# A change to a kernel

A Trainium2 kernel in raw Bass. Each change is traced through the code before it is run; then its result is given, and at the end why.

## The inputs

From the reference program:

~~~python
kernel_name = 'mk_audio_tower_d2_tok_aud1d256_r4_42f6e2'
~~~

The reference program's inputs, by name, type and shape:

~~~text
x: float32 [16, 4096]
L0_attn_Q: float32 [8, 32, 64]
L0_attn_K: float32 [8, 32, 64]
L0_attn_VO: float32 [8, 64, 64]
L0_ffn_gate_w: float32 [64, 16]
L0_ffn_gate_b: float32 [16]
L0_ffn_w1: float32 [16, 64, 128]
L0_ffn_b1: float32 [16, 128]
L0_ffn_w2: float32 [16, 128, 64]
L0_ffn_b2: float32 [16, 64]
L0_ffn_gamma: float32 [64]
L0_ffn_beta: float32 [64]
L1_attn_Wqk: float32 [128, 64]
L1_attn_Wv: float32 [64, 64]
L1_attn_Wpos: float32 [8, 3]
L1_attn_bpos: float32 [8]
L1_attn_Wproj: float32 [64, 64]
L1_attn_bproj: float32 [64]
L1_attn_gating: float32 [8]
L1_ffn_router_w: float32 [8, 64]
L1_ffn_w1: float32 [8, 64, 64]
L1_ffn_b1: float32 [8, 64]
L1_ffn_w2: float32 [8, 64, 64]
L1_ffn_b2: float32 [8, 64]
~~~

## The kernel

This version passes the check below. Parts that the changes do not touch are left out, as marked.

~~~python
from contextlib import ExitStack
import numpy as np
import concourse.bass as bass
from concourse import mybir
ALU = mybir.AluOpType
ACT = mybir.ActivationFunctionType
AX = mybir.AxisListType
F32 = mybir.dt.float32
F32R = mybir.dt.float32r
BF16 = mybir.dt.bfloat16
U32 = mybir.dt.uint32
P = 128
B, SIG = 16, 4096
# ... lines 14 to 28 left out
H = 8
PAIRS = H // 2
# ... lines 31 to 35 left out
HS = D // H + 1
ROWS = 6 * (D // H)
# ... lines 38 to 58 left out
def tower(nc, x, taps, consts, w_raw, gate_b0, w1_01, b1_0, w2_0, b2_0, gamma,
          split_sel, wpos, wproj, bproj, b1_1, w2_1, b2_1, out):
    with ExitStack() as ctx:
        def sb(name, shape, dt=F32):
            return ctx.enter_context(nc.sbuf_tensor(name, shape, dt))
        ps = ctx.enter_context(nc.psum_tensor("ps", [P, 8, 512], F32))
        res = sb("res", [P, NT, D])
        vall = sb("vall", [P, 2, H, B, D // H])
# ... lines 67 to 72 left out
        small = sb("small", [P, 4 + H])
        rowsc = sb("rowsc", [P, 3, NT])
        w64 = sb("w64", [P, 3, W64], BF16)
        selqk = sb("selqk", [P, H, 3, P], BF16)
        pexp = sb("pexp", [P, 2, H, 256])
        pmax = sb("pmax", [P, 2, H])
        psum = sb("psum", [P, 2, H])
        wps = sb("wps", [P, P])
        bprojb = sb("bprojb", [P, D])
        gb = sb("gb", [P, 2, D])
        posw = sb("posw", [P, 5, H])
# ... lines 84 to 103 left out
        ident = cst[:, o_id:o_id + P]
        cmp = cst[:, o_cmp:o_cmp + 4 * HS]
# ... lines 106 to 120 left out
        def tokens():
# ... lines 122 to 145 left out
            with nc.Block() as block:
                @block.sync
                def _(sp):
# ... lines 149 to 155 left out
                    for dst, src in ((gbs[:], gate_bias), (gates[:], w_raw[:, GATES]),
                                     (wps[0:D, 0:D], wproj), (wps[D:P, D:P], wproj),
# ... lines 158 to 283 left out
                def _(pool):
                    link = chain(pool, "tok_pool")
                    nc.gpsimd.memset(wps[:], 0.0).then_inc(s_wz, 1)
                    link(nc.gpsimd.memset(xab[:, :, B], 0.0))
                    pool.wait_ge(s_cst, 16)
                    link(nc.gpsimd.tensor_copy(ident_b[:], ident))
                    link(nc.gpsimd.tensor_tensor(fold[:], ident[:, 0:D], ident[:, D:P], ALU.add))
                @block.tensor
                def _(pe):
                    def turn(g):
                        for c in range(4):
                            pair = z[:, g // 2, 8 * (g % 2) + 2 * c:8 * (g % 2) + 2 * c + 2].rearrange("p b j -> p (b j)")
                            last = nc.tensor.transpose(ps[:, g, P * c:P * c + P], pair, ident)
# ... lines 297 to 312 left out
        class ColumnParts:
# ... lines 314 to 317 left out
            def turn(self, pe, c):
                if c >= 2:
                    pe.wait_ge(self.s_r, c - 1)
                for k in range(TC):
                    last = nc.tensor.transpose(ps[:, c % 2, P * k:P * k + P], x2[:, TC * c + k].rearrange("p a d -> p (a d)"), ident)
# ... lines 323 to 497 left out
        pos_in = bass.AP(tensor=wpos.tensor, offset=0, ap=[[0, P], [H, 5], [1, H]])
        bproj = bass.AP(tensor=bproj.tensor, offset=0, ap=[[0, P], [1, D]])
        gate_bias = bass.AP(tensor=gate_b0.tensor, offset=0, ap=[[0, P], [1, 16]])
        def attention0_and_experts0():
            scale = D ** -0.5
            QUADS = 2
# ... lines 504 to 509 left out
            q32 = [take_a(512).rearrange("p (g q) -> p g q", g=QUADS) for _ in range(2)]
            k32 = [take_a(512).rearrange("p (g q) -> p g q", g=QUADS) for _ in range(2)]
            e_sb = [take_a(1024).rearrange("p (j t k) -> p j t k", j=2, t=2) for _ in range(4)]
            a_sb = [mid[:, 1024 * n:1024 * n + 1024].rearrange("p (j c q) -> p j c q", j=2, c=2) for n in range(4)]
            val = [take_a(2 * H * D).rearrange("p (c v) -> p c v", c=2) for _ in range(2)]
            xs = [take_a(256).bitcast(BF16).rearrange("p (k q) -> p k q", k=2) for _ in range(2)]
            o_sb = [take_a(256) for _ in range(2)]
# ... lines 517 to 523 left out
            OT = ps[:, 7, 0:2 * D].rearrange("p (t d) -> p t d", t=2)
            s_xs, s_pr, s_out = (sem("L0_" + n) for n in ("xs_ready", "projected", "projection_in_sbuf"))
            s_S, s_mx, s_E, s_inv, s_A, s_AT, s_at = (sem("L0_" + n) for n in (
                "scores", "minus_max", "exps", "inverse_sums", "probabilities", "probabilities_turned", "turned_in_sbuf"))
            s_PV, s_O, s_OT, s_add = (sem("L0_" + n) for n in ("outputs", "outputs_in_sbuf", "outputs_turned", "added"))
# ... lines 529 to 533 left out
            def at(k):
                return (k // QUADS) % 2, k % QUADS
# ... lines 536 to 560 left out
            minus_w = tile(10776, 4 * H).rearrange("p (n h) -> p n h", n=4)
            raw_sel = mid[:, 0:H * 3 * P]
            d2 = big[:, 15872:16384].rearrange("p (t k) -> p t k", t=2)
            zb = small[:, 4:4 + H]
# ... lines 565 to 572 left out
            H1, Y, X, R = (lambda e, j: ps[:, 2 * (e % 2) + j]), (lambda e: ps[:, 4 + e % 2]), ps[:, 6], ps[:, 7]
# ... lines 574 to 577 left out
            with nc.Block() as block:
                @block.tensor
                def _(pe):
                    def columns_of(c):
                        pe.wait_ge(s_xf, c - 1)
                        pe.wait_ge(s_xc, c)
                        for k in range(TC):
                            last = nc.tensor.transpose(X[:, P * k:P * k + P], xf[:, P * k:P * k + P], ident)
# ... lines 586 to 597 left out
                    def weights(c):
# ... lines 599 to 601 left out
                        for k in range(TC):
                            last = nc.tensor.transpose(ROUTE(c, 3)[0:E, P * k:P * k + P], comb[:, k], ident)
# ... lines 604 to 616 left out
                    def second(e, s):
# ... lines 618 to 622 left out
                        for j in range(2):
                            last = nc.tensor.matmul(Y(e)[D * j:D * j + D], w2s[0][:, 2 * e + j], hid[e % 2][j], start=True, stop=True)
# ... lines 625 to 632 left out
                    def duos(c, q):
                        known = isinstance(c, int)
                        for e in range(DUOS):
# ... lines 636 to 642 left out
                            if e == COLUMNS and (not known or c < CH - 2):
                                if known and c == 0:
                                    pe.wait_ge(s_O, B)
# ... lines 646 to 652 left out
                    def project(n, par, i):
# ... lines 654 to 661 left out
                        else:
                            c = n - V0N
                            for m, (kind, start, stop) in enumerate(kinds):
                                last = nc.tensor.matmul(M, xs[par][:, kind, P * c:P * c + P], w64[:, m, V0:V0 + H * D], start=start, stop=stop)
                        last.then_inc(s_pr, 1)
                    def scores(k):
                        par, g = at(k)
                        for tq in range(2):
                            for i in range(4):
                                r = slice(32 * i, 32 * i + 32)
                                last = nc.tensor.matmul(S[:, i, tq], q32[par][r, g, P * tq:P * tq + P], k32[par][r, g], start=True, stop=True)
                        last.then_inc(s_S, 1)
                    def turn(r, R):
                        pe.wait_ge(s_A, R + 1)
                        for j in range(2):
                            if not isinstance(R, int) or R >= 1:
                                pe.wait_ge(s_at, 2 * R - 1 + j)
                            for c in range(2):
                                for tq in range(2):
                                    last = nc.tensor.transpose(AT[:, j, c, P * tq:P * tq + P], e_sb[r % 4][:, j, tq, P * c:P * c + P], ident)
                            last.then_inc(s_AT, 1)
                    def outputs_turn(par):
                        for tq in range(2):
                            last = nc.tensor.matmul(OT[:, tq], o_sb[par][:, P * tq:P * tq + P], fold[:], start=True, stop=True)
                        last.then_inc(s_OT, 1)
# ... lines 687 to 697 left out
                    def slot(j, k, more=True, route=None):
                        N = 2 * QUADS * j + k
# ... lines 700 to 702 left out
                        if more or k < 2 * QUADS - 1:
# ... lines 704 to 712 left out
                        if g == 1 and (not known or b >= 1):
                            pe.wait_ge(s_O, b)
                            pe.wait_ge(s_out, 2 * N + (2 if not more and par == 1 else 6))
                            outputs_turn(1 - par)
# ... lines 717 to 727 left out
                        if g == 0:
                            if not known or N >= 1:
                                pe.wait_ge(s_out, 2 * N + 4)
                                pe.wait_ge(s_O, b)
# ... lines 732 to 740 left out
                    for k in range(2 * QUADS):
                        slot(0, k)
                    with pe.Fori(1, B // 2 - 1) as j:
                        for k in range(2 * QUADS):
                            slot(j, k)
                    for k in range(2 * QUADS - 1):
                        slot(B // 2 - 1, k, False)
                    for c in range(2):
                        pe.wait_ge(s_nx, 2 * c + 2)
                        pe.wait_ge(s_E, 4 * B - 1)
                        for k in range(TC):
                            last = nc.tensor.transpose(ps[:, c, P * k:P * k + P], x2[:, TC * c + k].rearrange("p a d -> p (a d)"), ident)
                        last.then_inc(s_tr, 1)
                    slot(B // 2 - 1, 2 * QUADS - 1, False, route=lambda: logits(0, 0))
                    outputs(2 * 2 * QUADS - 1, 4 * B - 1)
                    hidden(0, 0, 0)
                    pe.wait_ge(s_O, B)
                    pe.wait_ge(s_add, B - 1)
                    outputs_turn((B - 1) % 2)
# ... lines 760 to 770 left out
                def _(act):
# ... lines 772 to 794 left out
                    def pos_exps(h):
                        act.wait_ge(s_pmax, h + 1)
                        for tq in range(2):
                            nc.scalar.activation(pexp[:, tq, h], pexp[:, tq, h], ACT.Exp, scale=-1.0, bias=pmax[:, tq, h:h + 1],
                                                 accum_out=psum[:, tq, h:h + 1]).then_inc(s_pexp, 1)
# ... lines 800 to 829 left out
                    def exps(r, R):
# ... lines 831 to 833 left out
                        for jj in range(2):
                            for tq in range(2):
                                last = nc.scalar.activation(e_sb[r % 4][:, jj, tq, 0:NW], S[:, 2 * (r % 2) + jj, tq, 0:NW], ACT.Exp, scale=-1.0,
                                                            bias=minus[r % 4][:, jj, tq:tq + 1], accum_out=total[r % 4][:, jj, tq:tq + 1])
                        last.then_inc(s_E, 1)
                    def o_out(b, par):
                        act.wait_ge(s_PV, 2 * QUADS * (b + 1))
                        if not isinstance(b, int) or b >= 2:
                            act.wait_ge(s_OT, b - 1)
                        nc.scalar.activation(o_sb[par], O[:, par], ACT.Copy).then_inc(s_O, 1)
                    def slot(j, k, more=True, then=None):
                        N = 2 * QUADS * j + k
# ... lines 846 to 848 left out
                        if (not known or N >= 1) and (more or (par, g) in ((0, 0), (0, 1))):
                            if g == 1 and (not known or b >= 1):
                                act.wait_ge(s_PV, 2 * QUADS * b)
# ... lines 852 to 854 left out
                        if more or par == 0:
                            if g == 0 and (not known or b >= 1):
                                act.wait_ge(s_S, 2 * b)
                            if g == 1 and (not known or b >= 1):
                                act.wait_ge(s_PV, 2 * QUADS * b)
                            project_out(*first_of(k), FIRST + 2 * N)
                        if more or k < 2 * QUADS - 1:
# ... lines 862 to 864 left out
                        if more or k < 2 * QUADS - 1:
# ... lines 866 to 876 left out
                    for k in range(2 * QUADS):
                        slot(0, k)
                    with act.Fori(1, B // 2 - 1) as j:
                        for k in range(2 * QUADS):
                            slot(j, k)
                    for k in range(2 * QUADS):
                        slot(B // 2 - 1, k, False, (lambda: columns_first()) if k == 2 * QUADS - 2 else None)
# ... lines 884 to 895 left out
                def _(dve):
# ... lines 897 to 954 left out
                    def duos(c, q):
# ... lines 956 to 960 left out
                        for e in range(DUOS):
# ... lines 962 to 968 left out
                            nc.vector.scalar_tensor_tensor(out=acc[q] if e == 0 else part[e % 2], in0=Y(e), scalar=b2s[:, e:e + 1], in1=cb[e % RING],
# ... lines 970 to 992 left out
                    def add(b):
                        dve.wait_ge(s_OT, b + 1)
                        rs = res[:, span(2 * b, 2)]
                        nc.vector.tensor_tensor(rs, rs, OT, ALU.add).then_inc(s_add, 1)
                    def slot(j, k, more=True, route=None):
                        N = 2 * QUADS * j + k
# ... lines 999 to 1001 left out
                        unit = more or k < 2 * QUADS - 1
# ... lines 1003 to 1030 left out
                    for k in range(2 * QUADS):
                        slot(0, k)
                    link.loop(lambda j: [slot(j, k) for k in range(2 * QUADS)], 1, B // 2 - 1, 2 * 2)
                    for k in range(2 * QUADS - 1):
# ... lines 1035 to 1037 left out
                    slot(B // 2 - 1, 2 * QUADS - 1, False, route=lambda: best(0))
# ... lines 1039 to 1056 left out
                def _(pool):
# ... lines 1058 to 1107 left out
                    for b in range(B):
                        for g in range(QUADS):
                            for R in (4 * b + 2 * g, 4 * b + 2 * g + 1):
                                weigh(R, R)
                            if g == 0 and b >= 2:
                                normalise(b - 2)
                            if g == 1 and b + 2 < B:
                                fetch(b + 2, b % 2)
                    normalise(B - 2)
                    normalise(B - 1)
                    e0_link_p = chain(pool, "e0_pool")
                    e0_link_p(nc.gpsimd.tensor_tensor(d2, dist, dist, ALU.mult))
                    e0_link_p(nc.gpsimd.tensor_scalar(minus_w, posw[:, 0:4], -1.0, None, ALU.mult))
                    e0_link_p(nc.gpsimd.tensor_scalar(zb, minus_w[:, 1], 0.0, None, ALU.mult))
                    e0_link_p(nc.gpsimd.tensor_tensor(zb, zb, minus_w[:, 3], ALU.add))
                    pool.wait_ge(own.s_nh, 1)
                    pool.wait_ge(e0_norm.s_nh, 1)
                    for c in range(CH):
                        duos(c)
                    own_root(CH - 1)
                    next_root(CH - 2)
                    next_root(CH - 1)
                @block.sync
                def _(sp):
                    def spread(c, q):
                        known = isinstance(c, int)
                        sp.wait_ge(s_ct, c + 1)
                        there = spread_w[span(c, 1)].rearrange("o e q -> (o e) q")
                        sp.dma_start(there, ct[q][0:E]).then_inc(s_cd, 16)
                        sp.wait_ge(s_cd, 16 * (c + 1))
                        for e in range(DUOS):
                            s = DUOS * c + e
                            if not known or s >= RING:
                                sp.wait_ge(s_m, s - RING + 1)
                            for j in range(2):
                                sp.dma_start(cb[e % RING][D * j:D * j + D], bc(there[2 * e + j:2 * e + j + 1], [D, 512])).then_inc(s_cb[e % RING], 16)
                    spread(0, 0)
                    sp.wait_ge(s_PV, 4 * B)
                    sp.dma_start(raw_sel, split_sel).then_inc(s_sel, 16)
                    spread(1, 1)
                    with sp.Fori(1, CH // 2) as j:
                        spread(2 * j, 0)
                        spread(2 * j + 1, 1)
                    sp.wait_ge(s_sel, 16)
                    for n in range(RING):
                        sp.wait_ge(s_cb[n], 32 * (DUOS // RING * CH))
        v1 = [mid[:, 512 * n:512 * n + 512].rearrange("p (c h s) -> p c h s", c=2, h=H) for n in range(2)]
        posv = mid[:, 1024:1024 + 2048].rearrange("p (t b d) -> p t b d", t=2, b=B)
        omg = mid[:, 5120:5136].rearrange("p (t h) -> p t h", t=2)
        xcol = big[:, 0:4096].rearrange("p (c q) -> p c q", c=CH)
        ct = big[:, 4096:6144].bitcast(BF16).rearrange("p (c q) -> p c q", c=CH)
        mo = big[:, 6144:11264]
        def attention1_and_experts1():
            scale = (D // H) ** -0.5
            QUADS = 2
            pos = [0]
            def take(n, dt=F32):
                a = big[:, pos[0]:pos[0] + n]
                pos[0] += n
                assert pos[0] <= 11264
                return a if dt == F32 else a.bitcast(dt)
            parts = [take(384, BF16).rearrange("p (s q) -> p s q", s=3) for _ in range(2)]
            qs = [take(128, BF16) for _ in range(4)]
            ks = [take(128, BF16) for _ in range(4)]
            qm = [take(128, BF16) for _ in range(2)]
            mhl = [take(128, BF16).rearrange("p (t m) -> p t m", t=2) for _ in range(2)]
            e_sb = [take(1024).rearrange("p (j c q) -> p j c q", j=2, c=2) for _ in range(4)]
            xs = [take(256).bitcast(BF16).rearrange("p (k q) -> p k q", k=2) for _ in range(2)]
            o_sb = [take(512).rearrange("p (g q) -> p g q", g=QUADS) for _ in range(2)]
            rest = [take(256) for _ in range(2)]
            work = take(320)
            mx = [work[:, 4 * n:4 * n + 4].rearrange("p (j t) -> p j t", j=2) for n in range(2)]
            rinv = work[:, 8:24].rearrange("p (t h) -> p t h", t=2)
            rgate = work[:, 24:40].rearrange("p (t h) -> p t h", t=2)
            blend = work[:, 64:64 + 2 * D].rearrange("p (t d) -> p t d", t=2)
            oT_sb = work[:, 192:192 + P]
            zero = work[:, 40:41]
            S = ps[:, 0:2].rearrange("p j (t k) -> p j t k", t=2)
            T = ps[:, 2:4].rearrange("p j (c q) -> p j c q", c=2)
            O = ps[:, 4].rearrange("p (g q) -> p g q", g=QUADS)
# ... lines 1188 to 1196 stand in the diff
            s_T, s_E, s_v, s_PV, s_O = (sem("L1_" + n) for n in ("turned_scores", "exps", "values_padded", "outputs", "outputs_in_sbuf"))
            s_OT, s_otr, s_bl, s_oTp, s_oT, s_y, s_fin = (sem("L1_" + n) for n in (
                "outputs_turned", "turned_outputs_read", "blended", "blend_turned", "blend_in_sbuf", "projected", "added"))
            s_zero = sem("L1_max_zeroed")
            link = chain(nc.vector, "L1_dve")
            norm = TileNorm("L1", link, mid[:, 6096:6144], 2)
            s_nx = sem("L1_next_normed")
            E = 8
            PART = 3 * E
            half = NT // 2
            c3 = mid[:, 3072:3072 + NT * 48].bitcast(BF16).rearrange("p (t r s) -> p t r s", t=NT, r=3)
            small_work = lambda first, n: mid[:, first:first + n * NT].rearrange("p (t e) -> p t e", t=NT)
            lg, comb = small_work(4608, E), small_work(4864, E)
            v8, pick = small_work(5136, E), small_work(5392, E)
            i8, idx = small_work(5648, E).bitcast(U32), small_work(5904, 2)
            wts = mid[:, 5968:5968 + 4 * NT].rearrange("p (e t) -> p e t", e=4)
            hid = [mo[:, 512 * n:512 * n + 512] for n in range(4)]
            wgt = [mo[:, 2048 + 512 * n:2560 + 512 * n] for n in range(4)]
            y_sb = mo[:, 4096:4608]
            yy = mo[:, 4608:4864].rearrange("p (t d) -> p t d", t=TC)
            GROUPS = 2
            X_BANK, LOGIT_BANK, WEIGHT_BANK = (0, 1, 0, 1, 5, 7, 7, 7), (2, 3, 2, 3, 5, 7, 7, 7), (4, 6, 4, 5)
            H1, CB, Y1, YT = (lambda g, n: ps[:, 2 * g + n]), (lambda n: ps[:, 4 + n]), ps[:, 6], ps[:, 7]
            turned_weights = lambda d: ps[0:96, WEIGHT_BANK[d // 2], 256 * (d % 2):256 * (d % 2) + 256].bitcast(BF16)
            s_tr, s_xc, s_lg, s_lc, s_dv, s_ex = (sem("e1_" + n) for n in ("x_turned", "x_columns", "logits", "logits_out", "gap", "gap_exp"))
            s_c3, s_ctp, s_ct, s_pad3 = (sem("e1_" + n) for n in ("weight_parts", "weights_turned", "weights_ready", "weight_parts_zeroed"))
            s_h, s_hid, s_cb, s_wgt, s_w2 = (sem("e1_" + n) for n in ("hidden", "activated", "weights_spread", "weighted", "second_done"))
            s_ysb, s_yt, s_done, s_out = (sem("e1_" + n) for n in ("sum_in_sbuf", "sum_turned", "added", "stored"))
            def at(k):
                return (k // PAIRS) % 2, k % PAIRS
            def head(j):
                return slice(64 * j, 64 * j + 64)
            with nc.Block() as block:
                @block.tensor
                def _(pe):
                    def project(b, par):
                        pe.wait_ge(s_xs, b + 1)
                        if not isinstance(b, int) or b >= 1:
                            pe.wait_ge(s_parts, b)
                        if not isinstance(b, int) or b >= 3:
                            pe.wait_ge(s_otr, b - 2)
                        if not isinstance(b, int) or b >= 4:
                            pe.wait_ge(s_fin, b - 3)
                        for n, kind in enumerate((0, 0, 1)):
                            last = nc.tensor.matmul(QK, w64[:, n, QK1], xs[par][:, kind], start=(n == 0), stop=(n == 2))
                        last.then_inc(s_qkp, 1)
                    def stack(par, p):
                        for n, out_ in enumerate((QS, KS)):
                            for part in range(3):
                                last = nc.tensor.matmul(out_, selqk[:, 2 * p + n, part], parts[par][:, part], start=(part == 0), stop=(part == 2))
                        last.then_inc(s_st, 1)
                    def scores(k):
                        for j in range(2):
                            for tq in range(2):
                                last = nc.tensor.matmul(S[:, j, tq], qs[k % 4][head(j), P * tq:P * tq + P], ks[k % 4][head(j)], start=True, stop=True)
                        last.then_inc(s_S, 1)
                    def turned_scores(k):
                        for j in range(2):
                            for c in range(2):
                                last = nc.tensor.matmul(T[:, j, c], ks[k % 4][head(j), P * c:P * c + P], qm[k % 2][head(j)], start=True, stop=True)
                        last.then_inc(s_T, 1)
                    def outputs(k):
                        par, p = at(k)
                        g = p // 2
                        for c in range(2):
                            n = P - c
                            for i in range(4):
# ... lines 1264 to 1269 stand in the diff
                        par, p = at(k)
                        b = 2 * j + par
                        if "unit" in do:
                            pe.wait_ge(s_q, U + 2)
                            pe.wait_ge(s_k, U + 2)
                            pe.wait_ge(s_max, U + 1)
                            scores(k + 1)
                            if p == 2:
                                pe.wait_ge(s_parts, b + 2)
                            stack(at(k + 2)[0], at(k + 2)[1])
                        if "turned" in do and (not known or U >= 1):
                            pe.wait_ge(s_qm, U)
# ... lines 1282 to 1289 stand in the diff
                        if "tail" in do:
                            if p == 0 and "unit" in do:
                                project(b + 1, (par + 1) % 2)
                            if p == 2 and (not known or b >= 2):
                                pe.wait_ge(s_bl, b - 1)
# ... lines 1295 to 1309 stand in the diff
                                pe.wait_ge(s_v, b + 1)
                            if not known or U >= 5:
                                pe.wait_ge(s_O, PAIRS * j + (k - 3) // 2)
                            outputs(k - 3)
                    project(0, 0)
                    pe.wait_ge(s_parts, 1)
                    stack(0, 0)
                    pe.wait_ge(s_q, 1)
                    pe.wait_ge(s_k, 1)
                    stack(0, 1)
                    scores(0)
                    for k in range(2 * PAIRS):
                        slot(0, k)
                    with pe.Fori(1, B // 2) as j:
                        for k in range(2 * PAIRS):
                            slot(j, k)
                    slot(B // 2, 0, ("turned", "tail"))
                    slot(B // 2, 1, ("pv", "tail"))
                    def x_turn(c):
                        pe.wait_ge(s_nx, 2 * c + 2)
                        if c < 2:
                            pe.wait_ge(s_max, UNITS)
                        elif c < 4:
                            pe.wait_ge(s_xc, c - 1)
                        elif c == 4:
                            pe.wait_ge(s_k, UNITS)
                        elif c == 5:
                            pe.wait_ge(s_qm, UNITS)
                        else:
                            pe.wait_ge(s_lc, c)
                        for k in range(TC):
                            last = nc.tensor.transpose(ps[:, X_BANK[c], P * k:P * k + P], x2[:, TC * c + k].rearrange("p a d -> p (a d)"), ident)
                        last.then_inc(s_tr, 1)
                    def logits(c):
                        pe.wait_ge(s_xc, c + 1)
                        if c < 2:
                            pe.wait_ge(s_E, UNITS)
                        elif c < 4:
                            pe.wait_ge(s_lc, c - 1)
                        for k in range(TC):
                            last = nc.tensor.matmul(ps[:, LOGIT_BANK[c], E * k:E * k + E], xcol[0:D, c, P * k:P * k + P], gates[0:D, ROUTER], start=True, stop=True)
                        last.then_inc(s_lg, 1)
                    def weights(d):
                        pe.wait_ge(s_c3, d // 4 + 1)
                        for k in range(TC):
                            last = nc.tensor.transpose(turned_weights(d)[:, P * k:P * k + P], c3[:, TC * d + k].rearrange("p r s -> p (r s)"), ident_b[:])
                        last.then_inc(s_ctp, 1)
                    def hidden(c, g):
                        s = GROUPS * c + g
                        if s == 0:
                            pe.wait_ge(s_xc, 4)
                        elif s == 1:
                            pe.wait_ge(s_lc, 4)
                        else:
                            pe.wait_ge(s_hid, s - 1)
                        for n in range(2):
                            h = slice(D * n, D * n + D)
                            last = nc.tensor.matmul(H1(g, n), wst[1][h, P * (2 * g + n):P * (2 * g + n) + P], xcol[h, c], start=True, stop=True)
                        last.then_inc(s_h, 1)
                    def spread(c, g):
                        s = GROUPS * c + g
                        pe.wait_ge(s_ct, 2 if s < 2 else 4 if s < 7 else CH)
                        if s == 0:
                            pe.wait_ge(s_lc, 5)
                        if s >= 1:
                            pe.wait_ge(s_wgt, s)
                        for n in range(2):
                            last = nc.tensor.matmul(CB(n), selb[:, 2 * g + n], ct[0:PART, c], start=True, stop=True)
                        last.then_inc(s_cb, 1)
                    def second(c, g):
                        s = GROUPS * c + g
                        if g == 0 and c >= 1:
                            pe.wait_ge(s_ysb, c)
                        pe.wait_ge(s_wgt, s + 1)
                        for n in range(2):
                            last = nc.tensor.matmul(Y1[D * n:D * n + D], w2s[1][:, 2 * g + n], wgt[2 * g + n], start=(g == 0), stop=(g == GROUPS - 1))
                        if g == 0:
                            last = nc.tensor.matmul(Y1[0:D], b2p[:], ct[0:96, c], start=False, stop=False)
                        last.then_inc(s_w2, 1)
                    def sum_turn(c):
# ... lines 1390 to 1399 left out
                    slot(B // 2, 2, ("tail",))
                    logits(0)
                    x_turn(2)
                    slot(B // 2, 3, ("tail",))
# ... lines 1404 to 1408 left out
                    slot(B // 2, 6, ("tail",))
                    x_turn(5)
                    logits(4)
                    slot(B // 2, 7, ("tail",))
                    logits(5)
                    hidden(0, 0)
                    pe.wait_ge(s_O, QUADS * B)
# ... lines 1416 to 1445 left out
                def _(act):
# ... lines 1447 to 1457 left out
                    def slot(j, k, do=("unit", "exp", "o")):
# ... lines 1459 to 1462 left out
                        if "unit" in do:
                            stack_out(U + 2, k + 2)
                        if p % 2 == 0 and (not known or b >= 1) and "o" in do:
                            g = p // 2
                            act.wait_ge(s_PV, QUADS * b - 1 + g)
                            if g == 0 and (not known or b >= 3):
                                act.wait_ge(s_OT, b - 2)
                            nc.scalar.activation(o_sb[(par + 1) % 2][:, g], O[:, g], ACT.Copy).then_inc(s_O, 1)
                        if p == 0 and "unit" in do:
                            high(b + 1, (par + 1) % 2)
                        if "exp" in do and (not known or U >= 1):
# ... lines 1474 to 1477 left out
                        if p == 2 and (not known or b >= 2):
                            act.wait_ge(s_oTp, b - 1)
                            if not known or b >= 3:
                                act.wait_ge(s_y, b - 2)
                            nc.scalar.activation(oT_sb, BT, ACT.Copy).then_inc(s_oT, 1)
# ... lines 1483 to 1540 left out
                def _(dve):
# ... lines 1542 to 1564 left out
                    def slot(j, k, do=("unit",)):
# ... lines 1566 to 1569 left out
                        if "unit" in do:
# ... lines 1571 to 1574 left out
                            nc.vector.tensor_tensor(qm[k % 2], qs[k % 4], MT, ALU.add).then_inc(s_qm, 1)
                            max_parts(U + 1, k + 1)
                        if p == 0 and "unit" in do:
# ... lines 1578 to 1583 left out
                        if p == 3 and (not known or 1 <= b <= B):
                            dve.wait_ge(s_OT, b)
                            link(nc.vector.reciprocal(rinv, by_head[:, :, :, HS - 1]))
# ... lines 1587 to 1589 left out
                            nc.vector.tensor_tensor(blend.rearrange("p t (h d) -> p t h d", h=H), by_head[:, :, :, 0:HS - 1],
                                                    bc(rgate.unsqueeze(3), [P, 2, H, D // H]), ALU.mult).then_inc(s_otr, 1)
                        if p == 3 and (not known or b >= 2):
                            dve.wait_ge(s_y, b - 1)
                            rs = res[:, span(2 * (b - 2), 2)]
                            nc.vector.tensor_tensor(rs, rs, Y, ALU.add).then_inc(s_fin, 1)
# ... lines 1596 to 1693 left out
                def _(pool):
# ... lines 1695 to 1706 left out
                    def pad(b, par):
                        if not isinstance(b, int) or b >= 2:
                            pool.wait_ge(s_PV, QUADS * (b - 1))
                        for c in range(2):
                            last = nc.gpsimd.tensor_copy(v1[par][:, c, :, 0:HS - 1], vall[:, c, :, b])
                        last.then_inc(s_v, 1)
                    def add_pos(b):
                        pool.wait_ge(s_otr, b + 1)
# ... lines 1715 to 1747 left out
                def _(sp):
                    def store(c):
                        sp.wait_ge(s_done, c + 1)
                        for tq in range(2):
                            for first, n in ((0, 112), (112, 16 - tq)):
                                src = res[first:first + n].rearrange("p (b t) d -> p b t d", t=2)
                                sp.dma_start(out[bass.ds(2 * c, 2), P * tq + first:P * tq + first + n].rearrange("b w d -> w b d"),
                                             src[:, bass.ds(2 * c, 2), tq]).then_inc(s_out, 16)
# ... lines 1756 to 1758 left out
        def attention_prep1():
            posT = big[:, 0:4096].rearrange("p (h c q) -> p h c q", h=H, c=2)
# ... lines 1761 to 1768 left out
            with nc.Block() as block:
                @block.tensor
                def _(pe):
                    def pos_turn(h):
                        if h >= 2:
                            pe.wait_ge(s_ptc, h - 1)
                        for n in range(2):
                            for tq in range(2):
                                last = nc.tensor.transpose(ps[:, 4 + h % 2, 256 * n + P * tq:256 * n + P * tq + P], pexp[:, tq, h, P * n:P * n + P], ident)
# ... lines 1778 to 1794 left out
                    def values_turn(h):
# ... lines 1796 to 1798 left out
                        for tq in range(2):
                            last = nc.tensor.transpose(ps[:, 4 + h % 2, P * tq:P * tq + P], pvT[h % 2][:, P * tq:P * tq + P], ident)
# ... lines 1801 to 1807 left out
                    pe.wait_ge(s_ptc, H)
                    pe.wait_ge(s_vo, CH)
                    for h in range(H + 1):
                        if h < H:
# ... lines 1812 to 1815 left out
                def _(act):
# ... lines 1817 to 1822 left out
                    for h in range(H):
# ... lines 1824 to 1828 left out
                def _(dve):
# ... lines 1830 to 1835 left out
                    link(nc.vector.tensor_tensor(pinv, pinv, bc(gt.unsqueeze(1), [P, 2, H]), ALU.mult))
                    link(nc.vector.tensor_tensor(gsum, psum[:], pinv, ALU.mult))
                    link(nc.vector.tensor_tensor(gsum, gsum, bc(st[:, 24:32].unsqueeze(1), [P, 2, H]), ALU.add))
                    link(nc.vector.reciprocal(gsum, gsum))
                    link(nc.vector.tensor_tensor(pinv, pinv, gsum, ALU.mult))
                    link(nc.vector.tensor_tensor(omg, gsum, bc(st[:, 24:32].unsqueeze(1), [P, 2, H]), ALU.mult))
                    for c in range(CH + 3):
# ... lines 1843 to 1846 left out
                        if c >= 3:
                            d = c - 3
                            dve.wait_ge(s_v, d + 1)
                            v = ps[:, 2 + d % 2, 0:TC * D].rearrange("p (b t h d) -> p b t h d", b=2, t=2, h=H)
# ... lines 1851 to 1853 left out
                    for h in range(H):
                        dve.wait_ge(s_pvt, h + 1)
                        shape = [P, 2, B, D // H]
# ... lines 1857 to 1859 left out
                def _(pool):
                    link = chain(pool, "a1_pad")
                    for n in range(2):
                        link(nc.gpsimd.memset(v1[n], 0.0))
                        link(nc.gpsimd.memset(v1[n][:, :, :, HS - 1:HS], 1.0))
# ... lines 1865 to 1893 left out
def constant_table():
    f = np.float32
    ident = np.eye(P, dtype=f)
# ... lines 1897 to 1911 left out
    cmp = np.zeros((P, 4 * HS))
    for i in range(4):
        for s in range(HS):
            cmp[32 * i + s, HS * i + s] = 1
    return np.concatenate([a.reshape(P, -1).astype(f) for a in (ident, dft, iota, dist, sel1, neg, cmp)], axis=1)
def stack_table():
    hd = D // H
    sel = np.zeros((P, H, 3, P), np.float32)
# ... lines 1920 to 1960 left out
~~~

## The check

Each version is built for the chip and then run in the instruction-level simulator with its race detector on. The run must end, and the outputs must be finite and agree with the reference within bounds. A version can fail by a data race, a semaphore race, a deadlock, NaN or inf, wrong values, a read of memory that it has not written, or a refusal by the build. The simulator fills memory that was never written with NaN and refuses most reads of bytes that still belong to an earlier tile.

## Change 1, to the kernel above

~~~diff
--- before.py
+++ after.py
@@ -1188,9 +1188,9 @@
             QS, KS = ps[:, 5, 0:256], ps[:, 5, 256:512]
             QK, BT = ps[:, 6, 0:256], ps[:, 6, 256:384]
             Y = ps[:, 6, 384:512].rearrange("p (t d) -> p t d", t=2)
-            OT = ps[:, 6, 0:2 * H * HS].rearrange("p (t r) -> p t r", t=2)
-            MT = ps[:, 7, 0:P].bitcast(BF16)
-            by_head = OT.rearrange("p t (h s) -> p t h s", h=H)
+            OT = ps[:, 6:8, 0:2 * P].rearrange("p t (g r) -> p t g r", g=QUADS)
+            MT = ps[:, 7, 2 * P:3 * P].bitcast(BF16)
+            by_head = OT.rearrange("p t g (i s) -> p t (g i) s", i=4)
             s_xs, s_qkp, s_hi, s_rest, s_md, s_parts = (sem("L1_" + n) for n in ("xs_ready", "qk_projected", "qk_hi", "qk_rest", "qk_mid", "parts_ready"))
             s_st, s_q, s_k = (sem("L1_" + n) for n in ("stacked", "q_in_sbuf", "k_in_sbuf"))
             s_S, s_max, s_mhl, s_mtp, s_qm = (sem("L1_" + n) for n in ("scores", "max", "max_parts", "max_turned", "q_with_max"))
@@ -1264,6 +1264,15 @@
                                 last = nc.tensor.matmul(O[32 * i:32 * i + 32, g], v1[par][0:n, c, 4 * g + i], e_sb[(k + i // 2) % 4][0:n, i % 2, c],
                                                         start=(c == 0), stop=(c == 1))
                         last.then_inc(s_PV, 1)
+                    def projected(b):
+                        pe.wait_ge(s_oT, b - 1)
+                        nc.tensor.matmul(Y.rearrange("p t d -> p (t d)"), oT_sb, wps[:], start=True, stop=True).then_inc(s_y, 1)
+                    def outputs_turn(b, par):
+                        pe.wait_ge(s_O, QUADS * b)
+                        for tq in range(2):
+                            for g in range(QUADS):
+                                last = nc.tensor.transpose(OT[:, tq, g], o_sb[(par + 1) % 2][:, g, P * tq:P * tq + P], ident)
+                        last.then_inc(s_OT, 1)
                     def slot(j, k, do=("unit", "turned", "pv", "tail")):
                         U = 2 * PAIRS * j + k
                         known = isinstance(j, int)
@@ -1282,8 +1291,15 @@
                             if not known or U >= 2:
                                 pe.wait_ge(s_E, U - 1)
                             turned_scores(k - 1)
+                        if p == 3 and (not known or b >= 1) and "tail" in do:
+                            if not known or b >= 2:
+                                projected(b)
+                            if not known or b <= B:
+                                outputs_turn(b, par)
                         if "unit" in do:
                             pe.wait_ge(s_mhl, U + 1)
+                            if p == 0 and (not known or b >= 2):
+                                pe.wait_ge(s_otr, b - 1)
                             for tq in range(2):
                                 last = nc.tensor.transpose(MT[:, P * tq:P * tq + P], mhl[k % 2][:, tq], ident_b[:])
                             last.then_inc(s_mtp, 1)
@@ -1295,15 +1311,6 @@
                                 if "unit" not in do:
                                     pe.wait_ge(s_fin, b - 2)
                                 nc.tensor.transpose(BT, blend.rearrange("p t d -> p (t d)"), ident).then_inc(s_oTp, 1)
-                            if p == 3 and (not known or b >= 2):
-                                pe.wait_ge(s_oT, b - 1)
-                                nc.tensor.matmul(Y.rearrange("p t d -> p (t d)"), oT_sb, wps[:], start=True, stop=True).then_inc(s_y, 1)
-                            if p == 3 and (not known or 1 <= b <= B):
-                                pe.wait_ge(s_O, QUADS * b)
-                                for tq in range(2):
-                                    for g in range(QUADS):
-                                        last = nc.tensor.matmul(OT[:, tq, 4 * HS * g:4 * HS * g + 4 * HS], o_sb[(par + 1) % 2][:, g, P * tq:P * tq + P], cmp, start=True, stop=True)
-                                last.then_inc(s_OT, 1)
                         if "pv" in do and p % 2 == 1 and (not known or U >= 3):
                             pe.wait_ge(s_E, U - 1)
                             if p == 3:
~~~

### Trace

1. The diff, hunk by hunk.
- Hunk 1: `OT` moves from bank 6, columns 0:2*H*HS (144), to `ps[:, 6:8, 0:2 * P]`: t picks bank 6 or 7, g picks 128 columns. `MT` moves from bank 7 words 0:128 to words 256:384. `by_head` becomes p, t, (g i), s with s of 32.
- Hunk 2: new helpers `projected(b)` (s_oT, s_y, `Y`) and `outputs_turn(b, par)` (s_O, s_OT, `OT`). The compaction matmul by `cmp` becomes a transpose by `ident`.
- Hunk 3: at p == 3 the helpers are called before the `MT` transposes. At p == 0, b >= 2, a new wait on s_otr precedes `MT`.
- Hunk 4: the old calls at the end of the slot go.

2. Shapes. `wps[0:D]` and `wps[D:P]` give D = 64, so the head width is 8 and HS = 9. `ps[:, 6:8, 0:256]` with g = 2 gives r = 128. Splitting r with i = 4 gives s = 32, and (g i) merges because g strides 128 = 4*32. `by_head[:, :, :, HS - 1]` is [P, 2, 8], as `rinv` is. `by_head[:, :, :, 0:HS - 1]` is [P, 2, 8, 8], as the blend view is. Each transpose writes 128 fp32 columns inside one bank. Input, identity and output are fp32. `MT` keeps 128 words, so 256 bf16, on a word boundary. The two DVE operations on `by_head` take one PSUM tensor each; the other blend input, `rgate`, is SBUF. These operands are legal.

3. Does row 32i+s of `o_sb` hold head 4g+i, element s? The matmul writes `O[32 * i:32 * i + 32, g]` from `v1[par][0:n, c, 4 * g + i]`, which has 32 columns (512 = 2*8*32). After the transpose, column 32i+s of group g is that element, and `by_head` index 4g+i agrees. Are all 128 rows written? The four i cover all partitions, and `v1` is memset to 0.0 with 1.0 at HS-1, so the rows above 8 are zeros. ACT copies the whole `O[:, g]`. No unwritten bytes are read, and the denominator stays at index 8.

4. Conditions of the moved calls. Old: the projection for b >= 2, the turn for 1 <= b <= B. New: outer b >= 1, inner b >= 2 and b <= B. With j = 0: b = 0 none, b = 1 the turn only. The Fori has b from 2 to 15, both. `slot(8, 3, ("tail",))` has b = 16, both. `slot(8, 7, ("tail",))` has b = 17, only the projection with s_oT >= 16. Counts of s_y and s_OT are the same, 16 each.

5. Can the earlier place in the slot deadlock? Take b = 5, p = 3, U = 23. `outputs_turn` waits s_O >= 10. ACT reaches it in its slot p = 2 (U = 22) after s_PV >= 10. PE gives the tenth s_PV in slot p = 1 of b = 5, where `outputs(k - 3)` finishes batch 4. ACT's `stack_out` there needs the stack of U+2, issued by PE at U = 22. `projected(5)` waits s_oT >= 4; ACT does that in the same slot from s_oTp >= 4, which PE gave at p = 2. Parts of the ACT slot are left out. Nothing printed asks for the `MT` of U = 23, so no cycle shows.

6. Bank 7 now carries two tensors: can PE write `OT` there while DVE reads `MT`? The reader of `MT` is the DVE add into `qm[k % 2]`, incrementing s_qm. In slot U, `pe.wait_ge(s_qm, U)` stands before the p == 3 calls. At U = 23 that is 23 adds, all through U = 22. The next `MT` is written only after `outputs_turn`. For b = 16 the wait in `slot(B // 2, 0, ("turned", "tail"))` is s_qm >= 128, the last add. The Trainium skill, on PSUM, counts any two engines in one bank and quadrant as a collision even at disjoint columns; this wait covers that.

7. Can PE write `MT` of the same slot while DVE reads the fresh `OT`? PE issues OT(5), then MT(23). DVE in slot p = 3 runs the `qm` add, which consumes MT(23), before `dve.wait_ge(s_OT, b)`. The wait on s_mtp is in left-out lines, but the add needs it and is unchanged. So the `by_head` reads begin after MT(23) has landed.

8. The next `MT`, U = 24, is p = 0 of b = 6: `pe.wait_ge(s_otr, b - 1)` asks 5. s_otr rises to 5 on the blend, the last `by_head` reader of b = 5. At b = 2 it asks 1, from the first turn; at b = 1 there was none. Does this wait hang? DVE reaches s_otr 5 needing s_OT 5 and MT(23), both issued by PE in slot 23. The s_mhl for U = 24 comes from `max_parts(U + 1)`, ahead of the blend on DVE. No cycle.

9. Bank 6, the t = 0 half, columns 0:256, overlaps `QK`. `project(b + 1)` writes it at p = 0; PE at p = 2 waits s_parts >= b + 2, so its readers are done before p = 3. The following `project(b + 2)` waits s_otr >= b and s_fin >= b - 1. `BT` is read by ACT before s_oT, which `projected` waits on. DVE reads `Y` after its own wait on s_OT, so the turn right behind `projected` does not meet that read.

10. The `OT` of b = 16 in bank 7 against the expert work. Does any bank 7 use come before DVE has read it? `X_BANK[5]` = 7: `x_turn(5)` waits on s_qm UNITS, which does not cover the blend. It is issued after `slot(B // 2, 6, ("tail",))`, where b = 17 and PE waits s_bl >= 16 and s_fin >= 15. DVE increments s_fin to 15 in slot b = 16 after its `by_head` reads and blend. That orders it. `logits(5)` and later follow. The omitted lines between slots 3 and 6 are unseen; `x_turn(4)` is bank 5 and `logits(3)` bank 3, so the visible tables put nothing of theirs in bank 7.

11. Accumulation bits. The Trainium skill says that a first matmul or narrow transpose clears the whole bank's bits in its quadrants. In the attention part bank 6's only accumulation, `QK`, is three consecutive matmuls on PE; bank 7 has none open. Nothing is lost.

12. Weighing. No fault is found in shapes, counts or order. The riskiest access is the bank 7 sharing of `OT` with `MT`, closed by `pe.wait_ge(s_otr, b - 1)` at p == 0 and by the s_qm wait before the moved calls. The forecast is that the version passes; the residual doubt lies in left-out lines.

Verdict before the run: it passes the check (chance of passing: 90 in 100).

### Result

The version passed the check.

## Why change 1 passed

A near version failed with a data race:

~~~text
PsumBankConflict: PSUM bank conflict (core 0): PE WRITE(ps) and the earlier Activation READ(ps) both use PSUM bank 6, partitions 0-31, and nothing orders them: the earlier instruction is Activation instruction #699 and engine PE is only synchronized with Activation instructions through #698.
Prior Instruction I-6369 : ACT Activation wait:S[L1_blend_turned]>=1 out=[dt.float32@big_set+8640:[[16384, 128], [1, 128]]] in=[dt.float32@ps_set+3328:[[4096, 128], [1, 128]], 0, 1, 0] func=ActivationFunctionType.Copy  update:S[L1_blend_in_sbuf]++1
[cut]
~~~

From that version to this one:

~~~diff
--- before.py
+++ after.py
@@ -1265,4 +1265,7 @@
                                                         start=(c == 0), stop=(c == 1))
                         last.then_inc(s_PV, 1)
+                    def projected(b):
+                        pe.wait_ge(s_oT, b - 1)
+                        nc.tensor.matmul(Y.rearrange("p t d -> p (t d)"), oT_sb, wps[:], start=True, stop=True).then_inc(s_y, 1)
                     def outputs_turn(b, par):
                         pe.wait_ge(s_O, QUADS * b)
@@ -1289,6 +1292,9 @@
                                 pe.wait_ge(s_E, U - 1)
                             turned_scores(k - 1)
-                        if p == 3 and (not known or 1 <= b <= B) and "tail" in do:
-                            outputs_turn(b, par)
+                        if p == 3 and (not known or b >= 1) and "tail" in do:
+                            if not known or b >= 2:
+                                projected(b)
+                            if not known or b <= B:
+                                outputs_turn(b, par)
                         if "unit" in do:
                             pe.wait_ge(s_mhl, U + 1)
@@ -1306,7 +1312,4 @@
                                     pe.wait_ge(s_fin, b - 2)
                                 nc.tensor.transpose(BT, blend.rearrange("p t d -> p (t d)"), ident).then_inc(s_oTp, 1)
-                            if p == 3 and (not known or b >= 2):
-                                pe.wait_ge(s_oT, b - 1)
-                                nc.tensor.matmul(Y.rearrange("p t d -> p (t d)"), oT_sb, wps[:], start=True, stop=True).then_inc(s_y, 1)
                         if "pv" in do and p % 2 == 1 and (not known or U >= 3):
                             pe.wait_ge(s_E, U - 1)
~~~

The most breakable place is bank 6. `BT` is `ps[:, 6, 256:384]`, which ACT copies into `oT_sb`, incrementing s_oT; the t = 0 half of the new `OT` is bank 6, columns 0:256. The columns are disjoint, but the Trainium skill's PSUM page makes two engines in one bank and quadrant at once a collision, and the message applies the same rule.

In the passing version `projected(b)` stands just ahead of `outputs_turn(b, par)`, and its `pe.wait_ge(s_oT, b - 1)` makes PE wait until ACT has read `BT`. In the near version `outputs_turn` had moved to the front of the p == 3 work, while that wait stayed in the tail block, behind it. The prior instruction in the message, with `wait:S[L1_blend_turned]>=1`, is the first copy of `BT`, made at b = 2. Its offset 3328 is 6*512 + 256, the start of `BT`. The PE write is not named; it is likely the first transpose of `outputs_turn` for b = 2.

In bank 7 `pe.wait_ge(s_otr, b - 1)` keeps the next `MT` off DVE's reads of `OT`, and `pe.wait_ge(s_qm, U)` keeps `OT` off the read of `MT`. A version without either wait is not run.

The trace in hindsight. The forecast was right. Step 9 decided it: "`BT` is read by ACT before s_oT, which `projected` waits on" is the order that the near version lacked. Step 12 instead ranked the bank 7 sharing as riskiest.

Step 6 is false in "s_qm >= 128": at `slot(B // 2, 0, ...)` U is 2*4*8 + 0 = 64, so the wait is s_qm >= 64, which is still the last add.

Steps 5, 7, 8 and 10 rested partly on left-out ACT, DVE and expert lines. The result settles their deadlock and ordering doubts in the simulator; the chip is not run.

To carry over. When a PE write to a PSUM bank moves earlier in a slot, check that every wait which stood before it and covers another engine's read of that bank and quadrant, even in other columns, moves ahead of it too, unless a wait that still stands ahead of it covers that read.
